# Head MLP split into seven single-output-tile pieces spread over the next chunk's units, with half-bank placement

A Trainium2 kernel in raw Bass, reviewed for correctness before it was run.

## The reference

~~~python
import numpy as np
import jax
import jax.numpy as jnp
def _softmax(x, axis=-1):
    return jax.nn.softmax(x, axis=axis)
def _gelu(x):
    return jax.nn.gelu(x, approximate=True)
def _silu(x):
    return jax.nn.silu(x)
def _sigmoid(x):
    return jax.nn.sigmoid(x)
def _layernorm(x, axis=-1, eps=1e-05):
    m = jnp.mean(x, axis=axis, keepdims=True)
    v = jnp.var(x, axis=axis, keepdims=True)
    return (x - m) / jnp.sqrt(v + eps)
def _scatter_add(tgt, idx, src, axis=0):
    return tgt.at[idx].add(src)
def _segment_sum(src, seg, n):
    return jax.ops.segment_sum(src, seg, n)
kernel_name = 'mk_dlrm_tower_d1_rec_r8_5de726'
def setup_inputs(seed: int=0):
    np.random.seed(seed)
    _w = jnp.asarray
    def _rec_inputs():
        import jax
        import jax.numpy as jnp
        _tk = jax.random.key(seed)
        dense_ctx = jax.random.normal(jax.random.fold_in(_tk, 190), (1024, 16), jnp.float32)
        ids = jnp.stack([jax.random.randint(jax.random.fold_in(_tk, 200 + f), (1024,), 0, v, jnp.int32) for f, v in enumerate([125000, 125000, 12500, 1250, 1000, 1000, 12500, 1000, 1250, 1250, 125000, 12500, 1250, 1000, 12500, 1250, 1250, 1250, 1000, 1250, 1250, 1250, 1250, 1000, 1000, 1000, 1250, 12500, 12500, 1250, 12500, 1250])], axis=1)
        tbl_0 = 0.05 * jax.random.normal(jax.random.fold_in(_tk, 500 + 0), (125000, 64), jnp.float32)
        tbl_1 = 0.05 * jax.random.normal(jax.random.fold_in(_tk, 500 + 1), (125000, 64), jnp.float32)
        tbl_2 = 0.05 * jax.random.normal(jax.random.fold_in(_tk, 500 + 2), (12500, 64), jnp.float32)
        tbl_3 = 0.05 * jax.random.normal(jax.random.fold_in(_tk, 500 + 3), (1250, 64), jnp.float32)
        tbl_4 = 0.05 * jax.random.normal(jax.random.fold_in(_tk, 500 + 4), (1000, 64), jnp.float32)
        tbl_5 = 0.05 * jax.random.normal(jax.random.fold_in(_tk, 500 + 5), (1000, 64), jnp.float32)
        tbl_6 = 0.05 * jax.random.normal(jax.random.fold_in(_tk, 500 + 6), (12500, 64), jnp.float32)
        tbl_7 = 0.05 * jax.random.normal(jax.random.fold_in(_tk, 500 + 7), (1000, 64), jnp.float32)
        tbl_8 = 0.05 * jax.random.normal(jax.random.fold_in(_tk, 500 + 8), (1250, 64), jnp.float32)
        tbl_9 = 0.05 * jax.random.normal(jax.random.fold_in(_tk, 500 + 9), (1250, 64), jnp.float32)
        tbl_10 = 0.05 * jax.random.normal(jax.random.fold_in(_tk, 500 + 10), (125000, 64), jnp.float32)
        tbl_11 = 0.05 * jax.random.normal(jax.random.fold_in(_tk, 500 + 11), (12500, 64), jnp.float32)
        tbl_12 = 0.05 * jax.random.normal(jax.random.fold_in(_tk, 500 + 12), (1250, 64), jnp.float32)
        tbl_13 = 0.05 * jax.random.normal(jax.random.fold_in(_tk, 500 + 13), (1000, 64), jnp.float32)
        tbl_14 = 0.05 * jax.random.normal(jax.random.fold_in(_tk, 500 + 14), (12500, 64), jnp.float32)
        tbl_15 = 0.05 * jax.random.normal(jax.random.fold_in(_tk, 500 + 15), (1250, 64), jnp.float32)
        tbl_16 = 0.05 * jax.random.normal(jax.random.fold_in(_tk, 500 + 16), (1250, 64), jnp.float32)
        tbl_17 = 0.05 * jax.random.normal(jax.random.fold_in(_tk, 500 + 17), (1250, 64), jnp.float32)
        tbl_18 = 0.05 * jax.random.normal(jax.random.fold_in(_tk, 500 + 18), (1000, 64), jnp.float32)
        tbl_19 = 0.05 * jax.random.normal(jax.random.fold_in(_tk, 500 + 19), (1250, 64), jnp.float32)
        tbl_20 = 0.05 * jax.random.normal(jax.random.fold_in(_tk, 500 + 20), (1250, 64), jnp.float32)
        tbl_21 = 0.05 * jax.random.normal(jax.random.fold_in(_tk, 500 + 21), (1250, 64), jnp.float32)
        tbl_22 = 0.05 * jax.random.normal(jax.random.fold_in(_tk, 500 + 22), (1250, 64), jnp.float32)
        tbl_23 = 0.05 * jax.random.normal(jax.random.fold_in(_tk, 500 + 23), (1000, 64), jnp.float32)
        tbl_24 = 0.05 * jax.random.normal(jax.random.fold_in(_tk, 500 + 24), (1000, 64), jnp.float32)
        tbl_25 = 0.05 * jax.random.normal(jax.random.fold_in(_tk, 500 + 25), (1000, 64), jnp.float32)
        tbl_26 = 0.05 * jax.random.normal(jax.random.fold_in(_tk, 500 + 26), (1250, 64), jnp.float32)
        tbl_27 = 0.05 * jax.random.normal(jax.random.fold_in(_tk, 500 + 27), (12500, 64), jnp.float32)
        tbl_28 = 0.05 * jax.random.normal(jax.random.fold_in(_tk, 500 + 28), (12500, 64), jnp.float32)
        tbl_29 = 0.05 * jax.random.normal(jax.random.fold_in(_tk, 500 + 29), (1250, 64), jnp.float32)
        tbl_30 = 0.05 * jax.random.normal(jax.random.fold_in(_tk, 500 + 30), (12500, 64), jnp.float32)
        tbl_31 = 0.05 * jax.random.normal(jax.random.fold_in(_tk, 500 + 31), (1250, 64), jnp.float32)
        _rk = jax.random.fold_in(_tk, 7)
        W_top1 = 0.0441942 * jax.random.normal(jax.random.fold_in(_tk, 801), (512, 512), jnp.float32)
        W_top2 = 0.0441942 * jax.random.normal(jax.random.fold_in(_tk, 802), (512, 256), jnp.float32)
        W_top3 = 0.0625 * jax.random.normal(jax.random.fold_in(_tk, 803), (256, 1), jnp.float32)
        b_top1 = jnp.zeros((512,), jnp.float32)
        b_top2 = jnp.zeros((256,), jnp.float32)
        return (dense_ctx, ids, tbl_0, tbl_1, tbl_2, tbl_3, tbl_4, tbl_5, tbl_6, tbl_7, tbl_8, tbl_9, tbl_10, tbl_11, tbl_12, tbl_13, tbl_14, tbl_15, tbl_16, tbl_17, tbl_18, tbl_19, tbl_20, tbl_21, tbl_22, tbl_23, tbl_24, tbl_25, tbl_26, tbl_27, tbl_28, tbl_29, tbl_30, tbl_31, W_top1, b_top1, W_top2, b_top2, W_top3)
    dense_ctx, ids, tbl_0, tbl_1, tbl_2, tbl_3, tbl_4, tbl_5, tbl_6, tbl_7, tbl_8, tbl_9, tbl_10, tbl_11, tbl_12, tbl_13, tbl_14, tbl_15, tbl_16, tbl_17, tbl_18, tbl_19, tbl_20, tbl_21, tbl_22, tbl_23, tbl_24, tbl_25, tbl_26, tbl_27, tbl_28, tbl_29, tbl_30, tbl_31, W_top1, b_top1, W_top2, b_top2, W_top3 = _rec_inputs()
    def _L0_rec_setup():
        import jax, jax.numpy as jnp
        import numpy as np
        B = 256
        NUM_FIELDS = 32
        EMBED = 64
        P = NUM_FIELDS * (NUM_FIELDS - 1) // 2
        _ROW, _COL = np.triu_indices(NUM_FIELDS, k=1)
        ROW_IDX = jnp.asarray(_ROW, dtype=jnp.int32)
        COL_IDX = jnp.asarray(_COL, dtype=jnp.int32)
        key = jax.random.key(seed)
        k1, k2 = jax.random.split(key)
        emb_inputs = jax.random.normal(k1, (B, NUM_FIELDS, EMBED), dtype=jnp.float32)
        fan_in = P * EMBED
        fan_out = EMBED
        std = float(np.sqrt(2.0 / (fan_in + fan_out)))
        kernel = jax.random.normal(k2, (EMBED, P, EMBED), dtype=jnp.float32) * std
        return {'emb_inputs': emb_inputs, 'kernel': kernel}
    _L0_rec_all = _L0_rec_setup()
    _L0_rec_in = {k: v for k, v in _L0_rec_all.items() if k in ('kernel',)}
    del _L0_rec_all
    return {'dense_ctx': dense_ctx, 'ids': ids, 'tbl_0': tbl_0, 'tbl_1': tbl_1, 'tbl_2': tbl_2, 'tbl_3': tbl_3, 'tbl_4': tbl_4, 'tbl_5': tbl_5, 'tbl_6': tbl_6, 'tbl_7': tbl_7, 'tbl_8': tbl_8, 'tbl_9': tbl_9, 'tbl_10': tbl_10, 'tbl_11': tbl_11, 'tbl_12': tbl_12, 'tbl_13': tbl_13, 'tbl_14': tbl_14, 'tbl_15': tbl_15, 'tbl_16': tbl_16, 'tbl_17': tbl_17, 'tbl_18': tbl_18, 'tbl_19': tbl_19, 'tbl_20': tbl_20, 'tbl_21': tbl_21, 'tbl_22': tbl_22, 'tbl_23': tbl_23, 'tbl_24': tbl_24, 'tbl_25': tbl_25, 'tbl_26': tbl_26, 'tbl_27': tbl_27, 'tbl_28': tbl_28, 'tbl_29': tbl_29, 'tbl_30': tbl_30, 'tbl_31': tbl_31, 'W_top1': W_top1, 'b_top1': b_top1, 'W_top2': W_top2, 'b_top2': b_top2, 'W_top3': W_top3, 'L0_rec_kernel': _L0_rec_in['kernel']}
def reference(dense_ctx, ids, tbl_0, tbl_1, tbl_2, tbl_3, tbl_4, tbl_5, tbl_6, tbl_7, tbl_8, tbl_9, tbl_10, tbl_11, tbl_12, tbl_13, tbl_14, tbl_15, tbl_16, tbl_17, tbl_18, tbl_19, tbl_20, tbl_21, tbl_22, tbl_23, tbl_24, tbl_25, tbl_26, tbl_27, tbl_28, tbl_29, tbl_30, tbl_31, W_top1, b_top1, W_top2, b_top2, W_top3, L0_rec_kernel):
    import jax
    import jax.numpy as jnp
    def _L0_rec_ref(emb_inputs, kernel):
        import jax, jax.numpy as jnp
        import numpy as np
        B = 256
        NUM_FIELDS = 32
        EMBED = 64
        P = NUM_FIELDS * (NUM_FIELDS - 1) // 2
        _ROW, _COL = np.triu_indices(NUM_FIELDS, k=1)
        ROW_IDX = jnp.asarray(_ROW, dtype=jnp.int32)
        COL_IDX = jnp.asarray(_COL, dtype=jnp.int32)
        p = emb_inputs[:, ROW_IDX]
        q = emb_inputs[:, COL_IDX]
        return jnp.einsum('bne,hne,bnh->bn', p, kernel, q)
    e = jnp.stack([tbl_0[ids[:, 0]], tbl_1[ids[:, 1]], tbl_2[ids[:, 2]], tbl_3[ids[:, 3]], tbl_4[ids[:, 4]], tbl_5[ids[:, 5]], tbl_6[ids[:, 6]], tbl_7[ids[:, 7]], tbl_8[ids[:, 8]], tbl_9[ids[:, 9]], tbl_10[ids[:, 10]], tbl_11[ids[:, 11]], tbl_12[ids[:, 12]], tbl_13[ids[:, 13]], tbl_14[ids[:, 14]], tbl_15[ids[:, 15]], tbl_16[ids[:, 16]], tbl_17[ids[:, 17]], tbl_18[ids[:, 18]], tbl_19[ids[:, 19]], tbl_20[ids[:, 20]], tbl_21[ids[:, 21]], tbl_22[ids[:, 22]], tbl_23[ids[:, 23]], tbl_24[ids[:, 24]], tbl_25[ids[:, 25]], tbl_26[ids[:, 26]], tbl_27[ids[:, 27]], tbl_28[ids[:, 28]], tbl_29[ids[:, 29]], tbl_30[ids[:, 30]], tbl_31[ids[:, 31]]], axis=1)
    z = _L0_rec_ref(e, L0_rec_kernel)
    z = z.reshape(z.shape[0], -1)
    h = jnp.concatenate([z, dense_ctx], axis=1)
    h = jnp.maximum(h @ W_top1 + b_top1, 0.0)
    h = jnp.maximum(h @ W_top2 + b_top2, 0.0)
    y = h @ W_top3
    return y
_drawn_inputs = setup_inputs
def setup_inputs(seed=0):
    import zlib
    import numpy as np
    out = dict(_drawn_inputs(seed))
    spreads = {'b_top1': (0.0, 0.1), 'b_top2': (0.0, 0.1)}
    factors = {'tbl_0': 8.0,
     'tbl_1': 8.0,
     'tbl_2': 8.0,
     'tbl_3': 8.0,
     'tbl_4': 8.0,
     'tbl_5': 8.0,
     'tbl_6': 8.0,
     'tbl_7': 8.0,
     'tbl_8': 8.0,
     'tbl_9': 8.0,
     'tbl_10': 8.0,
     'tbl_11': 8.0,
     'tbl_12': 8.0,
     'tbl_13': 8.0,
     'tbl_14': 8.0,
     'tbl_15': 8.0,
     'tbl_16': 8.0,
     'tbl_17': 8.0,
     'tbl_18': 8.0,
     'tbl_19': 8.0,
     'tbl_20': 8.0,
     'tbl_21': 8.0,
     'tbl_22': 8.0,
     'tbl_23': 8.0,
     'tbl_24': 8.0,
     'tbl_25': 8.0,
     'tbl_26': 8.0,
     'tbl_27': 8.0,
     'tbl_28': 8.0,
     'tbl_29': 8.0,
     'tbl_30': 8.0,
     'tbl_31': 8.0,
     'L0_rec_kernel': 8.0}
    for name, (base, spread) in spreads.items():
        noise = np.random.default_rng([zlib.crc32(name.encode()), seed]).standard_normal(out[name].shape)
        drawn = base * np.exp(spread * noise) if base else spread * noise
        out[name] = jnp.asarray(drawn.astype(out[name].dtype))
    for name, factor in factors.items():
        out[name] = (out[name] * factor).astype(out[name].dtype)
    return out
~~~

## The kernel before

This version passed the check below.

~~~python
from contextlib import ExitStack
import numpy as np
import concourse.bass as bass
from concourse import mybir
F32 = mybir.dt.float32
I32 = mybir.dt.int32
ALU = mybir.AluOpType
ACT = mybir.ActivationFunctionType
AXIS = mybir.AxisListType
P = 128
BATCH, FIELDS, EMBED, DENSE = 1024, 32, 64, 16
HIDDEN1, HIDDEN2 = 512, 256
CHUNK = 256
CHUNKS = BATCH // CHUNK
CT = CHUNK // P
TILES = BATCH // P
COUPLES = FIELDS // 2
QUADS = FIELDS // 4
NQUAD = CHUNKS * QUADS
MT1, MT2 = HIDDEN1 // P, HIDDEN2 // P
BANK = 512
GROUPS = 4
def part_list():
    parts = []
    for k in range(QUADS):
        parts.append((k, None, None))
        for m in (2 * k, 2 * k + 1):
            parts += [(k, m, 2 * cp) for cp in range(k)]
    return parts
PARTS = part_list()
NPART = len(PARTS)
BATCH_PAIRS = [0, 0, 1, 1, 1, 1, 2, 2]
def unit_list():
    units = []
    for k in range(QUADS):
        own = [n for n in range(NPART) if PARTS[n][0] == k]
        units.append(("inner", own[0], 0))
        couples = [(x, m) for x in range(0, k - 1, 2) for m in range(2)][:BATCH_PAIRS[k]]
        firsts = [own[1 + m * k + x] for x, m in couples]
        batch = [("batch", n, t) for n in firsts for t in range(CT)]
        fields = [("fields", n, 0) for n in own[1:] if n not in firsts and n - 1 not in firsts]
        count = len(batch) + len(fields)
        places = [x * count // len(batch) for x in range(len(batch))]
        units += [batch.pop(0) if x in places else fields.pop(0) for x in range(count)]
    return units
UNITS = unit_list()
NU = len(UNITS)
NUNIT = CHUNKS * NU
FIRST_OF = [u for u in range(NU) if UNITS[u][0] == "inner"]
SUMMED = [u for u in range(NU) if UNITS[u][0] != "batch"]
NS = len(SUMMED)
BATCHED = [u for u in range(NU) if UNITS[u][0] == "batch"]
NB = len(BATCHED)
FIRST_PARTS = [UNITS[u][1] for u in BATCHED if UNITS[u][2] == 0]
BIL_RING, PROD_RING, ROWS_RING, IN_RING = 3, 8, 3, 4
BATCH_UNITS = 4
BATCHES = NS // BATCH_UNITS
GROUP_BATCHES = 32 // BATCH_UNITS
REDUCE_LAG = 3
SUM_LAG = 2
SEL_WIDTH = 30 + 32
K_DMA = 8
def summed_before(u):
    q, r = divmod(u, NU)
    return q * NS + sum(1 for v in SUMMED if v < r)
def batched_before(u):
    q, r = divmod(u, NU)
    return q * NB + sum(1 for v in BATCHED if v < r)
def unit_at(a):
    q, r = divmod(a, NS)
    return q * NU + SUMMED[r]
def block_list():
    blocks = [[], []]
    for k, m, c in PARTS:
        for i in range(2):
            for s in range(2):
                f = 4 * k
                if m is not None:
                    blocks[s].append((2 * m + s, 2 * (c + i), 2 * (c + i) + 1, None, None))
                elif i == 0:
                    blocks[s].append((f + 2 + s, f, f + 1, None, None))
                else:
                    blocks[s].append([(f + 2, f, f + 3, None, None), (f + 1, f, f + 2, None, None)][s])
    return blocks[0] + blocks[1]
BLOCKS = block_list()
NBLK = len(BLOCKS)
LEFT = (128 - 2 * NS) // 2
def slot_row(slot):
    s = slot % 64
    return slot // 64, 32 * (s % 4) + 2 * (s // 4)
def batch_place(first):
    at = FIRST_PARTS.index(first)
    return at // 4, 32 * (at % 4) + 32 - LEFT
def z_row(b, side):
    s, n = divmod(b, 2 * NPART)
    part, i = divmod(n, 2)
    for first in (part, part - 1):
        if first in FIRST_PARTS:
            half, row = batch_place(first)
            return 2 + half, row + 8 * s + 4 * (part - first) + 2 * i + side
    u = [v for v in range(NU) if UNITS[v][:2] in (("inner", part), ("fields", part))][0]
    a = summed_before(u)
    if UNITS[u][0] == "fields":
        bank, row = slot_row(2 * a + s)
        return 2 * bank + i, row + side
    if i == 1 and side != s:
        bank, row = slot_row(2 * a + 1)
        return 2 * bank, row + side
    bank, row = slot_row(2 * a)
    return 2 * bank + (s if i == 0 else 0), row + (side if i == 0 else s)
FREE_ROWS = sorted({(g, r) for g in range(GROUPS) for r in range(P)}
                   - {z_row(b, side) for b in range(NBLK) for side in range(2)})
def dense_of(k, side):
    bank, row = slot_row(2 * summed_before(FIRST_OF[k]) + 1)
    return FREE_ROWS.index((2 * bank + 1, row + side))
def pair_index(i, j):
    return i * (2 * FIELDS - i - 1) // 2 + j - i - 1
def transpose_unit(n):
    q, k = divmod(n, QUADS)
    first = q * NU + FIRST_OF[k]
    return max(first - 4, q * NU + FIRST_OF[k - 1] + 1) if k else max(first - 4, 0)
TRANSPOSED_AT = [[n for n in range(NQUAD) if transpose_unit(n) == u] for u in range(NUNIT)]
def reduce_unit(b):
    return unit_at((b + 1) * BATCH_UNITS - 1) + REDUCE_LAG
REDUCED_AT = {reduce_unit(b): b for b in range(BATCHES * CHUNKS) if reduce_unit(b) < NUNIT}
PIECES = ["l1a", "l1b", "l2", "l3"]
KEPT_BEFORE = [0, 2, 4, 6]
KEPT = 7
HEAD_AT = {reduce_unit((q + 1) * BATCHES + i + 1): (q, i) for q in range(CHUNKS - 1) for i in range(len(PIECES))}
USES = []
for _u in range(NUNIT):
    USES += [("quad", n) for n in TRANSPOSED_AT[_u]] + [("unit", _u)]
BANKS_OF = {use: at % BIL_RING for at, use in enumerate(USES)}
BEFORE = {use: USES[at - BIL_RING] for at, use in enumerate(USES) if at >= BIL_RING}
def interaction_tower(nc, ids, tables, dense_rows, k_blocks, w1, b1, w2, b2, w3, ident, selector, y):
    ctx = ExitStack()
    with ctx:
        def sb(name, shape, dt=F32):
            return ctx.enter_context(nc.sbuf_tensor(name, shape, dt))
        def pb(name, shape):
            return ctx.enter_context(nc.psum_tensor(name, shape, F32))
        def sem(name):
            return ctx.enter_context(nc.semaphore(name))
        ids_sb = sb("ids_sb", [P, TILES, FIELDS], I32)
        ident_sb = sb("ident_sb", [P, P])
        sel_sb = sb("sel_sb", [P, SEL_WIDTH])
        b1_sb = sb("b1_sb", [P, MT1])
        b2_sb = sb("b2_sb", [P, MT2])
        w1_sb = sb("w1_sb", [P, GROUPS, HIDDEN1])
        w2_sb = sb("w2_sb", [P, MT1, HIDDEN2])
        w3_sb = sb("w3_sb", [P, MT2])
        k_sb = sb("k_sb", [P, 2 * NPART, P])
        gathered = sb("gathered", [P, 2, CT, FIELDS * EMBED])
        emb = sb("emb", [P, 2, COUPLES, CHUNK])
        prod = sb("prod", [P, PROD_RING, 2, BANK])
        rows_prod = sb("rows_prod", [P, ROWS_RING, 16, EMBED])
        inner = sb("inner", [P, IN_RING, 2, CHUNK])
        z_rows = sb("z_rows", [P, CT, 2, P])
        z_sb = sb("z_sb", [P, GROUPS, CHUNK])
        h1_sb = sb("h1_sb", [P, MT1, CHUNK])
        h2_sb = sb("h2_sb", [P, MT2, CHUNK])
        y_sb = sb("y_sb", [P, TILES])
        bil = [pb(f"bil{i}", [P, 2, BANK]) for i in range(BIL_RING)]
        z_ps = pb("z_ps", [P, BANK])
        side_ps = pb("side_ps", [P, BANK])
        ids_loaded = sem("ids_loaded")
        consts_loaded = sem("consts_loaded")
        head_loaded = sem("head_loaded")
        k_loaded = [sem(f"k_loaded{k}") for k in range(QUADS)]
        quad_gathered = [sem(f"quad_gathered{i}") for i in range(2 * QUADS)]
        quad_transposed = sem("quad_transposed")
        emb_kept = sem("emb_kept")
        unit_done = sem("unit_done")
        unit_multiplied = sem("unit_multiplied")
        batch_reduced = sem("batch_reduced")
        rows_summed = sem("rows_summed")
        turned = sem("turned")
        rows_cleared = sem("rows_cleared")
        inner_cleared = sem("inner_cleared")
        dense_placed = [sem(f"dense_placed{i}") for i in range(IN_RING)]
        z_copied = sem("z_copied")
        head_done = sem("head_done")
        head_kept = sem("head_kept")
        y_stored = sem("y_stored")
        block = ctx.enter_context(nc.Block())
        def inner_batch(n):
            q, k = divmod(n, QUADS)
            return summed_before(q * NU + FIRST_OF[k]) // BATCH_UNITS
        @block.sync
        def _(sp):
            sp.dma_start(ids_sb[:, :, :], ids.rearrange("(p t) f -> p t f", p=P)).then_inc(ids_loaded, 16)
            def load_k(k):
                for first in range(2 * k * k, 2 * (k + 1) * (k + 1), K_DMA):
                    last = min(first + K_DMA, 2 * (k + 1) * (k + 1))
                    for s in range(2):
                        sp.dma_start(k_sb[s * EMBED:(s + 1) * EMBED, first:last, :].rearrange("p n h -> p (n h)"),
                                     k_blocks[:, (s * 2 * NPART + first) * P:(s * 2 * NPART + last) * P])\
                          .then_inc(k_loaded[k], 16)
            def place_dense(n):
                q, k = divmod(n, QUADS)
                if n < IN_RING:
                    sp.wait_ge(inner_cleared, 1)
                else:
                    sp.wait_ge(batch_reduced, inner_batch(n - IN_RING) + 1)
                for s in range(2):
                    sp.dma_start(inner[s * EMBED:s * EMBED + 1, n % IN_RING, 1, :],
                                 dense_rows[dense_of(k, s):dense_of(k, s) + 1, q * CHUNK:(q + 1) * CHUNK])\
                      .then_inc(dense_placed[n % IN_RING], 16)
            load_k(0)
            sp.dma_start(ident_sb[:, :], ident).then_inc(consts_loaded, 16)
            sp.dma_start(sel_sb[:, :], selector).then_inc(consts_loaded, 16)
            for n in range(IN_RING):
                place_dense(n)
            for k in range(1, 4):
                load_k(k)
            for k in range(4, QUADS):
                sp.wait_ge(emb_kept, k - 3)
                load_k(k)
            sp.dma_start(w1_sb[:, :, :], w1.rearrange("(g p) n -> p g n", p=P)).then_inc(head_loaded, 16)
            sp.dma_start(w2_sb[:, :, :], w2.rearrange("(g p) n -> p g n", p=P)).then_inc(head_loaded, 16)
            sp.dma_start(w3_sb[:, :], w3).then_inc(head_loaded, 16)
            sp.dma_start(b1_sb[:, :], b1).then_inc(head_loaded, 16)
            sp.dma_start(b2_sb[:, :], b2).then_inc(head_loaded, 16)
            for n in range(IN_RING, NQUAD):
                place_dense(n)
            sp.wait_ge(head_kept, CHUNKS * KEPT)
            sp.dma_start(y.rearrange("(p t) o -> p (t o)", p=P), y_sb[:, :]).then_inc(y_stored, 16)
            sp.wait_ge(y_stored, 16)
        @block.gpsimd
        def _(pool):
            pool.wait_ge(ids_loaded, 16)
            for n in range(NQUAD):
                q, k = divmod(n, QUADS)
                if q >= 2 and k == 0:
                    pool.wait_ge(unit_multiplied, (q - 1) * NU)
                for f in range(4):
                    for t in range(CT):
                        field = 4 * k + f
                        pool.indirect_dma_start(
                            gathered[:, q % 2, t, field * EMBED:(field + 1) * EMBED], None, tables[field],
                            bass.IndirectOffsetOnAxis(ap=ids_sb[:, q * CT + t, field:field + 1], axis=0),
                        ).then_inc(quad_gathered[n % (2 * QUADS)], 16)
        @block.scalar
        def _(act):
            def sum_rows(u):
                q, (_, part, t) = u // NU, UNITS[u % NU]
                v = batched_before(u)
                act.wait_ge(unit_multiplied, u + 1)
                if v == 0:
                    act.wait_ge(rows_cleared, 1)
                elif v % NB == 0:
                    act.wait_ge(turned, q)
                half, col = batch_place(part)
                for x in range(16):
                    row = rows_prod[:, v % ROWS_RING, x, :]
                    last = act.activation(row, row, ACT.Copy, accum_out=z_rows[:, t, half, col + x:col + x + 1])
                last.then_inc(rows_summed, 1)
            def copy_z(q, bank):
                if bank == 0:
                    act.wait_ge(batch_reduced, q * BATCHES + GROUP_BATCHES)
                    if q:
                        act.wait_ge(head_done, (q - 1) * len(PIECES) + 2)
                else:
                    act.wait_ge(turned, q + 1)
                act.activation(z_sb[:, 2 * bank:2 * bank + 2, :].rearrange("p g b -> p (g b)"), z_ps[:, :],
                               ACT.Copy).then_inc(z_copied, 1)
            def keep_head(q, i, bank):
                act.wait_ge(head_done, q * len(PIECES) + i + 1)
                if PIECES[i] in ("l1a", "l1b"):
                    for j in range(2):
                        n = 2 * i + j
                        act.activation(h1_sb[:, n, :], bank[:, j * CHUNK:(j + 1) * CHUNK], ACT.Relu,
                                       bias=b1_sb[:, n:n + 1]).then_inc(head_kept, 1)
                elif PIECES[i] == "l2":
                    for n in range(MT2):
                        act.activation(h2_sb[:, n, :], bank[:, n * CHUNK:(n + 1) * CHUNK], ACT.Relu,
                                       bias=b2_sb[:, n:n + 1]).then_inc(head_kept, 1)
                else:
                    act.activation(y_sb[:, q * CT:(q + 1) * CT], bank[:, 0:CT], ACT.Copy).then_inc(head_kept, 1)
            for u in range(NUNIT):
                if u >= SUM_LAG and UNITS[(u - SUM_LAG) % NU][0] == "batch":
                    sum_rows(u - SUM_LAG)
                if u in REDUCED_AT:
                    q, b = divmod(REDUCED_AT[u], BATCHES)
                    if b in (GROUP_BATCHES - 1, BATCHES - 1):
                        copy_z(q, b // GROUP_BATCHES)
                if u == min(HEAD_AT):
                    act.wait_ge(head_loaded, 16 * 5)
                if u in HEAD_AT:
                    keep_head(*HEAD_AT[u], side_ps)
            for u in range(NUNIT - SUM_LAG, NUNIT):
                if UNITS[u % NU][0] == "batch":
                    sum_rows(u)
            copy_z(CHUNKS - 1, 1)
            for i in range(len(PIECES)):
                keep_head(CHUNKS - 1, i, bil[i % BIL_RING][:, 0, :])
        @block.vector
        def _(dve):
            def keep_quad(n):
                q, k = divmod(n, QUADS)
                dve.wait_ge(quad_transposed, n + 1)
                banks = bil[BANKS_OF["quad", n]][:, :, 0:CHUNK].rearrange("p s (x b) -> p x s b", b=EMBED)
                out = emb[:, q % 2, 2 * k:2 * k + 2, :].rearrange("p c b -> p (c b)")
                out = out.rearrange("p (x s b) -> p x s b", s=2, b=EMBED)
                dve.tensor_copy(out, banks).then_inc(emb_kept, 1)
            def multiply(u):
                q, (kind, part, t) = u // NU, UNITS[u % NU]
                k, m, c = PARTS[part]
                x_y, e = bil[BANKS_OF["unit", u]], emb[:, q % 2, :, :]
                dve.wait_ge(unit_done, u + 1)
                if kind == "batch":
                    v = batched_before(u)
                    if v >= ROWS_RING:
                        dve.wait_ge(rows_summed, v - ROWS_RING + 1)
                    row = gathered[:, q % 2, t, 2 * c * EMBED:(2 * c + 8) * EMBED].unsqueeze(1)
                    dve.tensor_tensor(rows_prod[:, v % ROWS_RING, :, :].rearrange("p (j x) h -> p j (x h)", j=2),
                                      x_y[:, :, :], row.to_broadcast([P, 2, BANK]), ALU.mult).then_inc(unit_multiplied, 1)
                    return
                a = summed_before(u)
                out = prod[:, a % PROD_RING, :, :]
                if a >= PROD_RING:
                    dve.wait_ge(batch_reduced, (a - PROD_RING) // BATCH_UNITS + 1)
                if kind == "fields":
                    both = e[:, c:c + 2, :].rearrange("p c b -> p (c b)").unsqueeze(1)
                    dve.tensor_tensor(out, x_y[:, :, :], both.to_broadcast([P, 2, BANK]), ALU.mult)\
                       .then_inc(unit_multiplied, 1)
                    return
                n = q * QUADS + k
                a, b = 2 * k, 2 * k + 1
                if n >= IN_RING:
                    dve.wait_ge(batch_reduced, inner_batch(n - IN_RING) + 1)
                dve.tensor_tensor(out[:, 0, :].rearrange("p (j b) -> p j b", j=2), x_y[:, :, 0:CHUNK],
                                  e[:, a:a + 1, :].to_broadcast([P, 2, CHUNK]), ALU.mult)
                dve.tensor_tensor(inner[EMBED:P, n % IN_RING, 0, :], x_y[EMBED:P, 0, CHUNK:BANK],
                                  e[EMBED:P, b, :], ALU.mult)
                dve.tensor_tensor(inner[0:EMBED, n % IN_RING, 0, :], x_y[0:EMBED, 1, CHUNK:BANK],
                                  e[0:EMBED, a, :], ALU.mult).then_inc(unit_multiplied, 1)
            dve.memset(inner[:, :, 1, :], 0.0).then_inc(inner_cleared, 1)
            dve.memset(z_rows[:, :, :, :], 0.0).then_inc(rows_cleared, 1)
            for u in range(NUNIT):
                for n in TRANSPOSED_AT[u]:
                    keep_quad(n)
                multiply(u)
        @block.tensor
        def _(pe):
            def wait_banks(use):
                kind, at = BEFORE.get(use, (None, 0))
                if kind == "unit":
                    pe.wait_ge(unit_multiplied, at + 1)
                elif kind == "quad":
                    pe.wait_ge(emb_kept, at + 1)
            def transpose_quad(n):
                q, k = divmod(n, QUADS)
                pe.wait_ge(quad_gathered[n % (2 * QUADS)], 16 * 4 * CT * (q // 2 + 1))
                wait_banks(("quad", n))
                for c in range(2):
                    for t in range(CT):
                        for s in range(2):
                            rows = slice(s * EMBED, (s + 1) * EMBED)
                            at = (c * CT + t) * EMBED
                            last = pe.transpose(bil[BANKS_OF["quad", n]][:, s, at:at + EMBED],
                                                gathered[rows, q % 2, t, (2 * k + c) * P:(2 * k + c + 1) * P],
                                                ident_sb[rows, rows])
                last.then_inc(quad_transposed, 1)
            def bilinear(u):
                q, (kind, part, t) = u // NU, UNITS[u % NU]
                k, m, c = PARTS[part]
                if kind == "inner":
                    if q == 0:
                        pe.wait_ge(k_loaded[k], 32 * -(-(4 * k + 2) // K_DMA))
                    pe.wait_ge(emb_kept, q * QUADS + k + 1)
                wait_banks(("unit", u))
                out, e = bil[BANKS_OF["unit", u]], emb[:, q % 2, :, :]
                if kind == "batch":
                    for s in range(2):
                        rows = slice(s * EMBED, (s + 1) * EMBED)
                        last = pe.matmul(out[:, s, :], e[rows, m, t * P:(t + 1) * P],
                                         k_sb[rows, 2 * part:2 * part + 4, :].rearrange("p n h -> p (n h)"),
                                         start=True, stop=True)
                    last.then_inc(unit_done, 1)
                    return
                for i in range(2):
                    n = 2 * part + i
                    for s in range(2):
                        rows = slice(s * EMBED, (s + 1) * EMBED)
                        if kind == "fields":
                            j = m
                        elif i == 0:
                            j = 2 * k + 1
                        else:
                            j = 2 * k + 1 if s == 0 else 2 * k
                        last = pe.matmul(out[:, s, i * CHUNK:(i + 1) * CHUNK], k_sb[rows, n, :], e[rows, j, :],
                                         start=True, stop=True)
                last.then_inc(unit_done, 1)
            def reduce_batch(b):
                pe.wait_ge(unit_multiplied, unit_at((b + 1) * BATCH_UNITS - 1) + 1)
                q, r = divmod(b, BATCHES)
                if b and r % GROUP_BATCHES == 0:
                    pe.wait_ge(z_copied, 2 * q + r // GROUP_BATCHES)
                for a in range(b * BATCH_UNITS, (b + 1) * BATCH_UNITS):
                    u = unit_at(a)
                    q, (kind, part, _) = u // NU, UNITS[u % NU]
                    for i in range(2):
                        bank, row = slot_row(2 * (a % NS) + i)
                        col, r = row // 32, row % 32
                        moving = prod[:, a % PROD_RING, i, :]
                        if kind == "inner" and i == 1:
                            n = q * QUADS + PARTS[part][0]
                            pe.wait_ge(dense_placed[n % IN_RING], 32 * (n // IN_RING + 1))
                            moving = inner[:, n % IN_RING, :, :].rearrange("p h b -> p (h b)")
                        last = pe.matmul(z_ps[32 * col:32 * (col + 1), :], sel_sb[:, 30 - r:62 - r], moving,
                                         start=r == 0, stop=bank == 0 and r == 30, tile_position=(0, 32 * col))
                last.then_inc(batch_reduced, 1)
                if (b + 1) % BATCHES == 0:
                    turn(b // BATCHES)
            def turn(q):
                pe.wait_ge(rows_summed, (q + 1) * NB)
                for t in range(CT):
                    for half in range(2):
                        at = half * CHUNK + t * P
                        for c in range(4):
                            rows = slice(32 * c, 32 * (c + 1))
                            last = pe.matmul(z_ps[rows, at:at + P], z_rows[:, t, half, rows], ident_sb[:, :],
                                             start=False, stop=t == CT - 1 and half == 1, tile_position=(0, 32 * c))
                last.then_inc(turned, 1)
            def head(q, i, bank):
                if PIECES[i] in ("l1a", "l1b"):
                    pe.wait_ge(z_copied, 2 * q + 2)
                    for j in range(2):
                        n = 2 * i + j
                        for g in range(GROUPS):
                            last = pe.matmul(bank[:, j * CHUNK:(j + 1) * CHUNK], w1_sb[:, g, n * P:(n + 1) * P],
                                             z_sb[:, g, :], start=g == 0, stop=g == GROUPS - 1)
                elif PIECES[i] == "l2":
                    for n in range(MT2):
                        for g in range(MT1):
                            last = pe.matmul(bank[:, n * CHUNK:(n + 1) * CHUNK], w2_sb[:, g, n * P:(n + 1) * P],
                                             h1_sb[:, g, :], start=g == 0, stop=g == MT1 - 1)
                else:
                    for t in range(CT):
                        for g in range(MT2):
                            last = pe.matmul(bank[:, t:t + 1], h2_sb[:, g, t * P:(t + 1) * P], w3_sb[:, g:g + 1],
                                             start=g == 0, stop=g == MT2 - 1)
                last.then_inc(head_done, 1)
            def side_head(u):
                q, i = HEAD_AT[u]
                if u == min(HEAD_AT):
                    pe.wait_ge(head_loaded, 16 * 5)
                if q or i:
                    pe.wait_ge(head_kept, q * KEPT + KEPT_BEFORE[i])
                head(q, i, side_ps)
            pe.wait_ge(consts_loaded, 32)
            for u in range(NUNIT):
                for n in TRANSPOSED_AT[u]:
                    transpose_quad(n)
                bilinear(u)
                if u in REDUCED_AT:
                    reduce_batch(REDUCED_AT[u])
                if u in HEAD_AT:
                    side_head(u)
            last = CHUNKS - 1
            for b in range(BATCHES * CHUNKS):
                if reduce_unit(b) >= NUNIT:
                    reduce_batch(b)
            pe.wait_ge(unit_multiplied, NUNIT)
            for i in range(len(PIECES)):
                pe.wait_ge(head_kept, last * KEPT + KEPT_BEFORE[0 if PIECES[i] == "l1b" else i])
                head(last, i, bil[i % BIL_RING][:, 0, :])
def kernel(**inputs):
    import concourse.bacc as bacc
    from concourse.bass_utils import run_bass_kernel_spmd
    get = {k: np.asarray(v) for k, v in inputs.items()}
    k = get["L0_rec_kernel"]
    k_blocks = np.empty((EMBED, NBLK, 2, EMBED), k.dtype)
    order = np.full((GROUPS, P), -1, np.int64)
    for b, (j, above, below, _, _) in enumerate(BLOCKS):
        for s, i in enumerate((above, below)):
            pair = pair_index(min(i, j), max(i, j))
            k_blocks[:, b, s] = k[:, pair] if i < j else k[:, pair].T
            order[z_row(b, s)] = pair
    order[order < 0] = FIELDS * (FIELDS - 1) // 2 + np.arange(DENSE)
    selector = np.zeros((P, SEL_WIDTH), np.float32)
    for s in range(2):
        selector[s * EMBED:(s + 1) * EMBED, SEL_WIDTH - 32 + s] = 1.0
    dense = get["dense_ctx"].reshape(P, TILES, DENSE).transpose(2, 1, 0).reshape(DENSE, BATCH)
    arrays = {
        "ids": get["ids"],
        "dense_rows": dense,
        "k_blocks": k_blocks.reshape(EMBED, -1),
        "w1": get["W_top1"][order.ravel()],
        "b1": get["b_top1"].reshape(MT1, P).T,
        "w2": get["W_top2"],
        "b2": get["b_top2"].reshape(MT2, P).T,
        "w3": get["W_top3"].reshape(MT2, P).T,
        "ident": np.eye(P, dtype=np.float32),
        "selector": selector,
    }
    arrays |= {f"tbl_{f}": get[f"tbl_{f}"] for f in range(FIELDS)}
    arrays = {f"in_{name}": np.ascontiguousarray(a) for name, a in arrays.items()}
    nc = bacc.Bacc("TRN2", target_bir_lowering=False, num_devices=1)
    aps = {name[3:]: nc.dram_tensor(name, a.shape, mybir.dt.from_np(a.dtype), kind="ExternalInput").ap()
           for name, a in arrays.items()}
    y = nc.dram_tensor("out_y", (BATCH, 1), F32, kind="ExternalOutput").ap()
    tables = [aps.pop(f"tbl_{f}") for f in range(FIELDS)]
    interaction_tower(nc, tables=tables, y=y, **aps)
    r = run_bass_kernel_spmd(nc, [arrays], core_ids=[0])
    return r.results[0]["out_y"]
~~~

## The change

The three dense layers of the head used to run in four pieces tied to the reduction batches of the following chunk. They now run as seven smaller pieces, one 128-row output tile of a layer each, at fixed unit offsets `PIECE_UNITS`, so that TensorE and ScalarE insert shorter blocks of head work between bilinear units. During the stream the pieces alternate between the two halves of `side_ps`. For the last chunk they spread over the six banks of the `bil` ring, so layer 1 can run ahead of ScalarE.

~~~diff
--- before.py
+++ after.py
@@ -122,12 +122,13 @@
 TRANSPOSED_AT = [[n for n in range(NQUAD) if transpose_unit(n) == u] for u in range(NUNIT)]
 def reduce_unit(b):
     return unit_at((b + 1) * BATCH_UNITS - 1) + REDUCE_LAG
 REDUCED_AT = {reduce_unit(b): b for b in range(BATCHES * CHUNKS) if reduce_unit(b) < NUNIT}
-PIECES = ["l1a", "l1b", "l2", "l3"]
-KEPT_BEFORE = [0, 2, 4, 6]
-KEPT = 7
-HEAD_AT = {reduce_unit((q + 1) * BATCHES + i + 1): (q, i) for q in range(CHUNKS - 1) for i in range(len(PIECES))}
+PIECES = [(1, n) for n in range(MT1)] + [(2, n) for n in range(MT2)] + [(3, 0)]
+KEPT_BEFORE = [0, 0, 0, 0, MT1, MT1, MT1 + MT2]
+KEPT = len(PIECES)
+PIECE_UNITS = [10, 15, 21, 27, 34, 40, 47]
+HEAD_AT = {(q + 1) * NU + u: (q, i) for q in range(CHUNKS - 1) for i, u in enumerate(PIECE_UNITS)}
 USES = []
 for _u in range(NUNIT):
     USES += [("quad", n) for n in TRANSPOSED_AT[_u]] + [("unit", _u)]
 BANKS_OF = {use: at % BIL_RING for at, use in enumerate(USES)}
@@ -258,24 +259,20 @@
             def copy_z(q, bank):
                 if bank == 0:
                     act.wait_ge(batch_reduced, q * BATCHES + GROUP_BATCHES)
                     if q:
-                        act.wait_ge(head_done, (q - 1) * len(PIECES) + 2)
+                        act.wait_ge(head_done, (q - 1) * len(PIECES) + MT1)
                 else:
                     act.wait_ge(turned, q + 1)
                 act.activation(z_sb[:, 2 * bank:2 * bank + 2, :].rearrange("p g b -> p (g b)"), z_ps[:, :],
                                ACT.Copy).then_inc(z_copied, 1)
             def keep_head(q, i, bank):
                 act.wait_ge(head_done, q * len(PIECES) + i + 1)
-                if PIECES[i] in ("l1a", "l1b"):
-                    for j in range(2):
-                        n = 2 * i + j
-                        act.activation(h1_sb[:, n, :], bank[:, j * CHUNK:(j + 1) * CHUNK], ACT.Relu,
-                                       bias=b1_sb[:, n:n + 1]).then_inc(head_kept, 1)
-                elif PIECES[i] == "l2":
-                    for n in range(MT2):
-                        act.activation(h2_sb[:, n, :], bank[:, n * CHUNK:(n + 1) * CHUNK], ACT.Relu,
-                                       bias=b2_sb[:, n:n + 1]).then_inc(head_kept, 1)
+                layer, n = PIECES[i]
+                if layer == 1:
+                    act.activation(h1_sb[:, n, :], bank, ACT.Relu, bias=b1_sb[:, n:n + 1]).then_inc(head_kept, 1)
+                elif layer == 2:
+                    act.activation(h2_sb[:, n, :], bank, ACT.Relu, bias=b2_sb[:, n:n + 1]).then_inc(head_kept, 1)
                 else:
                     act.activation(y_sb[:, q * CT:(q + 1) * CT], bank[:, 0:CT], ACT.Copy).then_inc(head_kept, 1)
             for u in range(NUNIT):
                 if u >= SUM_LAG and UNITS[(u - SUM_LAG) % NU][0] == "batch":
@@ -286,15 +283,16 @@
                         copy_z(q, b // GROUP_BATCHES)
                 if u == min(HEAD_AT):
                     act.wait_ge(head_loaded, 16 * 5)
                 if u in HEAD_AT:
-                    keep_head(*HEAD_AT[u], side_ps)
+                    q, i = HEAD_AT[u]
+                    keep_head(q, i, side_ps[:, i % 2 * CHUNK:(i % 2 + 1) * CHUNK])
             for u in range(NUNIT - SUM_LAG, NUNIT):
                 if UNITS[u % NU][0] == "batch":
                     sum_rows(u)
             copy_z(CHUNKS - 1, 1)
             for i in range(len(PIECES)):
-                keep_head(CHUNKS - 1, i, bil[i % BIL_RING][:, 0, :])
+                keep_head(CHUNKS - 1, i, bil[i % BIL_RING][:, i // BIL_RING % 2, 0:CHUNK])
         @block.vector
         def _(dve):
             def keep_quad(n):
                 q, k = divmod(n, QUADS)
@@ -423,20 +421,18 @@
                             last = pe.matmul(z_ps[rows, at:at + P], z_rows[:, t, half, rows], ident_sb[:, :],
                                              start=False, stop=t == CT - 1 and half == 1, tile_position=(0, 32 * c))
                 last.then_inc(turned, 1)
             def head(q, i, bank):
-                if PIECES[i] in ("l1a", "l1b"):
+                layer, n = PIECES[i]
+                if layer == 1:
                     pe.wait_ge(z_copied, 2 * q + 2)
-                    for j in range(2):
-                        n = 2 * i + j
-                        for g in range(GROUPS):
-                            last = pe.matmul(bank[:, j * CHUNK:(j + 1) * CHUNK], w1_sb[:, g, n * P:(n + 1) * P],
-                                             z_sb[:, g, :], start=g == 0, stop=g == GROUPS - 1)
-                elif PIECES[i] == "l2":
-                    for n in range(MT2):
-                        for g in range(MT1):
-                            last = pe.matmul(bank[:, n * CHUNK:(n + 1) * CHUNK], w2_sb[:, g, n * P:(n + 1) * P],
-                                             h1_sb[:, g, :], start=g == 0, stop=g == MT1 - 1)
+                    for g in range(GROUPS):
+                        last = pe.matmul(bank, w1_sb[:, g, n * P:(n + 1) * P], z_sb[:, g, :],
+                                         start=g == 0, stop=g == GROUPS - 1)
+                elif layer == 2:
+                    for g in range(MT1):
+                        last = pe.matmul(bank, w2_sb[:, g, n * P:(n + 1) * P], h1_sb[:, g, :],
+                                         start=g == 0, stop=g == MT1 - 1)
                 else:
                     for t in range(CT):
                         for g in range(MT2):
                             last = pe.matmul(bank[:, t:t + 1], h2_sb[:, g, t * P:(t + 1) * P], w3_sb[:, g:g + 1],
@@ -446,10 +442,10 @@
                 q, i = HEAD_AT[u]
                 if u == min(HEAD_AT):
                     pe.wait_ge(head_loaded, 16 * 5)
                 if q or i:
-                    pe.wait_ge(head_kept, q * KEPT + KEPT_BEFORE[i])
-                head(q, i, side_ps)
+                    pe.wait_ge(head_kept, q * KEPT + i)
+                head(q, i, side_ps[:, i % 2 * CHUNK:(i % 2 + 1) * CHUNK])
             pe.wait_ge(consts_loaded, 32)
             for u in range(NUNIT):
                 for n in TRANSPOSED_AT[u]:
                     transpose_quad(n)
@@ -463,10 +459,10 @@
                 if reduce_unit(b) >= NUNIT:
                     reduce_batch(b)
             pe.wait_ge(unit_multiplied, NUNIT)
             for i in range(len(PIECES)):
-                pe.wait_ge(head_kept, last * KEPT + KEPT_BEFORE[0 if PIECES[i] == "l1b" else i])
-                head(last, i, bil[i % BIL_RING][:, 0, :])
+                pe.wait_ge(head_kept, last * KEPT + KEPT_BEFORE[i])
+                head(last, i, bil[i % BIL_RING][:, i // BIL_RING % 2, 0:CHUNK])
 def kernel(**inputs):
     import concourse.bacc as bacc
     from concourse.bass_utils import run_bass_kernel_spmd
     get = {k: np.asarray(v) for k, v in inputs.items()}
~~~

## The check

The check is the build for the chip, then a run in the instruction-level simulator with its race detector on. The run must end, and the outputs must be finite and agree with the reference within bounds. The ways it can end:

A. it passes
B. a data race: two accesses to the same memory (SBUF, PSUM or DRAM) that nothing orders, a PSUM bank conflict among them
C. a semaphore race: a wait that different increments can meet, or an increment or clear that is not ordered with a wait and can change what the wait sees
D. deadlock or hang: instructions wait on each other for ever, whether the build finds the cycle, the simulator stops, or the run times out
E. NaN or inf turns up in an output or on the way
F. wrong values: finite, but they differ from the reference by more than the check allows
G. a read of memory that was never written or still holds another tile's data, or an access out of bounds
H. the build refuses the kernel: no space, an operand or instruction that the hardware rules do not allow, or a check of the builder such as low-precision accumulation
I. the chip stops the program with an error

## The review, before the run

**Counts.** `PIECES` has 4 + 2 + 1 = 7 entries, and `KEPT_BEFORE` and `PIECE_UNITS` also have 7. Each piece increments `head_done` once on its last matmul and `head_kept` once on its activation, so `KEPT = len(PIECES)` = 7 is exact. The final `sp.wait_ge(head_kept, CHUNKS * KEPT)` waits for 28, and 28 arrive. `keep_head` waits for `q * 7 + i + 1`. Only TensorE increments `head_done` and only ScalarE increments `head_kept`, both in program order, so no wait can be met by a foreign increment.

**`side_ps` (one bank, two halves).** This is the obvious suspect. TensorE writing one half while ScalarE reads the other would be a bank collision. The PSUM page of the Trainium skill says collisions go by bank and quadrant, not by address. `pe.wait_ge(head_kept, q * KEPT + i)` closes it: piece i starts only after all earlier pieces are evacuated, including piece 6 of the previous chunk when i = 0. A `start` that clears bits across the bank therefore destroys no live group.

**Final chunk, `bil` banks.** `bil[i % 3][:, i // 3 % 2, 0:CHUNK]` gives pieces 0–5 the six distinct (tensor, bank) pairs, because each `[P, 2, 512]` fp32 tensor is two banks. Piece 6 returns to bil0 bank 0. It waits for `head_kept` 21 + 6, so piece 0 has been read. Pieces 1–3 wait only for 21 and write banks nobody is reading. `pe.wait_ge(unit_multiplied, NUNIT)` precedes all of them, so VectorE is done with the ring.

**`h1_sb`, `h2_sb`.** Layer 2 in the stream waits for q·7+4 and q·7+5; in the tail it waits for 21+4. All four h1 tiles are kept in both cases. Layer 3 waits for +6. The next chunk's overwrite of h1 waits for `head_done` (q+1)·7+1, which follows every layer 2 read in TensorE order.

**`z_sb`.** Layer 1 waits for `z_copied` 2q+2. The next chunk's bank 0 copy waits for `(q - 1) * len(PIECES) + MT1`, which means all four layer 1 pieces are done. The bank 1 copy follows on the same ScalarE stream. The new constant matches the new split.

**Schedule and deadlock.** The unit list gives NU = 64, NS = 48, NB = 16 and BATCHES = 12.
- Within a chunk, reductions fall at offsets 6, 12, 18, 23, 28, 33, 38, 44, 50, 55 and 61. The last falls at offset 2 of the next chunk.
- `turn(q)` and `copy_z(q, 1)` are therefore at offset 2, ahead of the first piece at 10.
- Layer 1 ends at 27, before `copy_z(q+1, 0)` at 44.
- TensorE needs that copy only at 50. ScalarE's piece at 47 depends on TensorE reaching 47, so there is no cycle.
- When ScalarE waits in `keep_head` at unit u, it has already summed batch units through u−2. VectorE's `rows_summed` wait reaches back three batch units, and batch units are never adjacent, so TensorE can reach u.
- The largest key is 3·64+47 = 239, below 256, so no piece is dropped.
- `min(HEAD_AT)` is 74 on both engines. The `head_loaded` DMAs depend only on early `emb_kept` values and `inner_cleared`.

**Tail.** Only batch 47 has `reduce_unit` ≥ 256 (258). It runs, then `turn(3)`, then `copy_z(3, 1)` brings `z_copied` to 8, which is what layer 1 waits for.

**Shapes.** `bank` is now an access pattern of `[P, 256]`, matching the moving operands and the activation outputs. `bank[:, 0:CT]` and `bank[:, t:t + 1]` slice it for layer 3. Weight slices `n * P:(n + 1) * P` and bias columns use the per-layer n. The accumulation order over g is unchanged, so numerics are unchanged.

**Least trusted place.** The half-bank alternation in `side_ps` deserves the least trust, since it would collide if the wait were relaxed to i−1. As written it is fully serial.

Chances: A 95%, B 2%, C 0.5%, D 1%, E 0.2%, F 0.7%, G 0.2%, H 0.3%, I 0.1%.

Forecast: A

## The result

The version passed the check. It also gave the right result on a Trainium2 chip.

## An earlier try

An earlier version of this change failed with a data race:

~~~text
PsumBankConflict: PSUM bank conflict (core 0): PE WRITE(side_ps) and the earlier Activation READ(side_ps) both use PSUM bank 7, partitions 0-31, and nothing orders them: the earlier instruction is Activation instruction #291 and engine PE is only synchronized with Activation instructions through #258. Two engines may not access one 2048-byte PSUM bank within the same 32-partition quadrant at the same time, reads included and whether or not their bytes overlap (here partitions 0-127 on Activation and 0-127 on PE): the bank is one single-ported RAM per partition and the hardware does not arbitrate. On trn2 the NEFF runs to completion and NRT reports TRAINIUM_NC_ERROR_TYPE_PSUM_COLLISION (NRT_EXEC_COMPLETED_WITH_ERR, code 1004), a colliding read can return corrupted data and a colliding Activation or DVE write is mostly dropped; measured for every pairing of a PE write, an Activation read or write and a DVE read or write in one block, clean across quadrants and across banks. Order the two with a semaphore wait, or put them on different banks. (neuron-cc's scheduler fences such pairs, in a pass concourse does not run; Tile serializes the accesses to each PSUM bank.)
[cut]
~~~

From that version to this one:

~~~diff
--- before.py
+++ after.py
@@ -124,7 +124,7 @@
     return unit_at((b + 1) * BATCH_UNITS - 1) + REDUCE_LAG
 REDUCED_AT = {reduce_unit(b): b for b in range(BATCHES * CHUNKS) if reduce_unit(b) < NUNIT}
 PIECES = [(1, n) for n in range(MT1)] + [(2, n) for n in range(MT2)] + [(3, 0)]
-KEPT_BEFORE = [0, 0, 1, 2, MT1, MT1, MT1 + MT2]
+KEPT_BEFORE = [0, 0, 0, 0, MT1, MT1, MT1 + MT2]
 KEPT = len(PIECES)
 PIECE_UNITS = [10, 15, 21, 27, 34, 40, 47]
 HEAD_AT = {(q + 1) * NU + u: (q, i) for q in range(CHUNKS - 1) for i, u in enumerate(PIECE_UNITS)}
@@ -442,8 +442,8 @@
                 q, i = HEAD_AT[u]
                 if u == min(HEAD_AT):
                     pe.wait_ge(head_loaded, 16 * 5)
-                if q * KEPT + KEPT_BEFORE[i]:
-                    pe.wait_ge(head_kept, q * KEPT + KEPT_BEFORE[i])
+                if q or i:
+                    pe.wait_ge(head_kept, q * KEPT + i)
                 head(q, i, side_ps[:, i % 2 * CHUNK:(i % 2 + 1) * CHUNK])
             pe.wait_ge(consts_loaded, 32)
             for u in range(NUNIT):
~~~

## Which parts matter

Each of these was run through the same check:

- the change without its part at lines 269 to 290 (from `if PIECES[i] in ("l1a", "l1b"):`) of the kernel before: read memory that it had not written, or went out of bounds ("RuntimeError: Attempt to read data for sbuf tensor h1_sb (id: 22) accessed memory that's uninitialized")
- the change without its part at lines 427 to 438 (from `if PIECES[i] in ("l1a", "l1b"):`) of the kernel before: read memory that it had not written, or went out of bounds ("RuntimeError: Attempt to read data for sbuf tensor h2_sb (id: 23) accessed memory that's uninitialized")

## Why

**The shared bank in the stream.** All stream pieces write `side_ps`, declared `[P, BANK]` with 512 fp32, so it is one bank. The halves `side_ps[:, i % 2 * CHUNK:(i % 2 + 1) * CHUNK]` separate bytes, not banks. What orders TensorE's writes after ScalarE's reads is `pe.wait_ge(head_kept, q * KEPT + i)`. Each piece gives one `head_kept` increment, so piece i of chunk q starts only when all `7q + i` earlier pieces have been read.

The earlier try decides this point. It waited for `q * KEPT + KEPT_BEFORE[i]` with `[0, 0, 1, 2, MT1, MT1, MT1 + MT2]`, so piece 1 did not wait for piece 0, piece 2 for piece 1, piece 3 for piece 2, nor piece 5 for piece 4. It failed with `PsumBankConflict`, a PE write against an unordered Activation read of `side_ps`.

The tool's numbers fit the first possible place, if activations alone are counted from one:
- Chunk 0 has 16 batch units of 16 accumulating activations, plus two `copy_z`, which makes 258.
- Before unit 74, ScalarE also sums units 69 and 71, which makes 290. Piece 0's read is then #291.
- Piece 1 sits at unit 64 + 15 = 79. The earlier code emitted no `head_kept` wait there, because the value is 0.
- TensorE's latest knowledge of ScalarE was `pe.wait_ge(z_copied, 2 * q + 2)`, the second copy, #258. Through VectorE it knew only units up to 76 multiplied, whose `rows_summed` wait reaches chunk 0's last sum.

By the same reading, the writes of pieces 2, 3 and 5 would each have clashed with the read of the piece before; that was not run separately.

**The tail.** Here the wait may be weaker, because `bil[i % BIL_RING][:, i // BIL_RING % 2, 0:CHUNK]` gives pieces 0 to 5 six different banks. `pe.wait_ge(unit_multiplied, NUNIT)` frees them all from VectorE. Piece 6 returns to piece 0's bank but waits for `KEPT_BEFORE[6]` = 6. Had the index stayed at bank 0 only, piece 3 would write piece 0's bank with no wait on its read (not run).

**Activations between layers.** Both layer 2 pieces need four kept `h1_sb` tiles and layer 3 needs six kept pieces. The stream waits `i` are 4, 5 and 6; the tail values are 4, 4 and 6. All are large enough.

**`z_sb`.** The bank 0 `copy_z` for a later chunk waits for `(q - 1) * len(PIECES) + MT1`, the end of layer 1. Before that copy, at offset 44, ScalarE has already waited in `keep_head` for the pieces at offsets up to 40. With this schedule the older constant 2 would also have been covered by ScalarE's own order (not run). The line fits the new split but does not carry the order alone.

**The two engines' piece lists.** The runs with a part left out show that both sides must read `PIECES` the same way. With the old string tests on ScalarE, every tuple falls to the last branch, `h1_sb` is never written, and the run stops there. With the old tests on TensorE, every piece goes to layer 3 and reads `h2_sb` unwritten.

**Not settled.** The left-out runs say nothing about bank order. The earlier try differs from this version in two places, the table and the stream wait; only the stream wait's value explains a `side_ps` clash, but the two were not run apart. No timing is shown.

## On a chip

The version gave the right result on a Trainium2 chip, so for that run the output values are settled. In general, PSUM timing on silicon remains open after a simulator pass: the Trainium skill (PSUM — Partial Sum Buffer) says colliding reads can return wrong data near the edge of the overlap without an error, so the order rests on the `head_kept` wait in the code, not on a clean run. No speed is shown.

## The review in hindsight

The review was right. The deciding step was refusing to take the two halves of `side_ps` as separate: it said collisions "go by bank and quadrant, not by address", then closed the suspicion with `pe.wait_ge(head_kept, q * KEPT + i)`. It also said the bank "would collide if the wait were relaxed to i−1". That is what the earlier try did for pieces 1, 2, 3 and 5, and it failed with that conflict.

The tail was handled with the same care: six distinct banks were counted before the smaller waits were accepted.

One small point: on `z_sb` it said "The new constant matches the new split", which is true. It did not note that ScalarE's own program order already covers the copy, so that constant was not a risk in this schedule.

## What to carry to other kernels

When a PSUM bank is split into halves to ping-pong between a writing and a reading engine, check the wait against the bank, not the bytes. Where both touch the same 32-partition quadrants, the writer must wait for every earlier read of that bank and the reader for every earlier write, or the halves must move to different banks, where each reuse of a bank must still be covered by a wait. When one table of counts serves two places with different bank layouts, test each place on its own: a value safe for six banks may not be safe for one. When a work list changes its form, check that every engine walking it was changed too.
